# A change to a kernel

A Trainium2 kernel in raw Bass. Each change is traced through the code before it is run; then its result is given, and at the end why.

## The kernel

This version passes the check below. Parts that the changes do not touch are left out, as marked.

~~~python
from contextlib import ExitStack
import numpy as np
import concourse.bass as bass
from concourse import mybir
# ... lines 5 to 10 stand in the diff
P = 128
EPS = 1e-5
BIG = 2.0 ** 100
SLOPE = 0.2
TINY = 1e-16
class Step:
    def __init__(self, k, u, unroll, total):
        self.k, self.u, self.unroll, self.total = k, u, unroll, total
    def back(self, d):
        return Step(self.k, self.u - d, self.unroll, self.total)
    @property
    def n(self):
        return self.k * self.unroll + self.u
    def real(self):
        return not isinstance(self.k, int) or 0 <= self.n < self.total
    def first(self, count):
        return isinstance(self.k, int) and self.n < count
    def slot(self, ring):
# ... lines 29 to 45 stand in the diff
    E, RBF = edge_attr_64.shape
    NH0 = 8
    HD0 = H // NH0
    _, NH1, HD1 = a_l.shape
    HE = HD1 + 1
    NT = -(-N // P)
    NLAST = N - (NT - 1) * P
    COLS = 16
    NBLK = -(-E // (P * COLS))
    CC = NBLK * COLS
    REST = E - (NBLK - 1) * P * COLS
    RP, RR = REST // COLS, REST % COLS
    QUADS = CC // 4
    GJ = 2
    GE = GJ * P
    NG = (E + NT * (GE - 1)) // GE
    NG = -(-NG // 4) * 4
    NS = NG * GE
    MINUSED = -(-E // GE)
    REC = H + 4
    KVX = 3 * H
    ROW1 = NH1 * HE + NH1
# ... lines 68 to 70 left out
    kvx_dram = nc.dram_tensor("node_kvx", [N, KVX], F32, kind="Internal").ap()
    row1_dram = nc.dram_tensor("node_row1", [N, ROW1], F32, kind="Internal").ap()
    with ExitStack() as ctx:
        def sb(name, shape, dt=F32):
            return ctx.enter_context(nc.sbuf_tensor(name, shape, dt))
        def sem(name):
            return ctx.enter_context(nc.semaphore(name))
# ... lines 78 to 90 left out
        bqkv = sb("bqkv", [P, KVX])
# ... lines 92 to 97 left out
        gate_bc = sb("gate_bc", [P, 1])
# ... lines 99 to 104 left out
        work = sb("work", [P, NT * CC + NT * CC // 2])
        oh = work[:, NT * CC:].bitcast(BF16).rearrange("p (b c) -> p b c", b=NT)
        rank = work[:, 0:NT * CC].rearrange("p (b c) -> p b c", b=NT)
        acc0 = work[:, 0:NT * H].rearrange("p (t n) -> p t n", t=NT)
        acc1 = work[:, NT * H:NT * (H + NH1 * HE)].rearrange("p (t n) -> p t n", t=NT)
        hl = sb("hl", [P, NT, NH1])
        hrmax = sb("hrmax", [P, NT, NH1])
        mrun = sb("mrun", [P, NT, NH1])
# ... lines 113 to 116 left out
        tot_i = sb("tot_i", [P, NT], I32)
        nch = sb("nch", [P, NT])
        gend = sb("gend", [P, NT])
        off = sb("off", [P, NT])
# ... lines 121 to 127 stand in the diff
        at = [0]
        def carve(n):
            v = arena[:, at[0]:at[0] + n]
# ... lines 131 to 137 stand in the diff
        rbfT = carve(2 * 2 * P).rearrange("p (s c e) -> p s c e", s=2, c=2)
        hidT = carve(2 * 4 * 2 * P).rearrange("p (s m h e) -> p s m h e", s=2, m=2, h=2)
        recA = carve(4 * 4 * REC).rearrange("p (s c n) -> p s c n", s=4, c=4)
        src_i = carve(CC).bitcast(I32)
        dst_i = carve(CC).bitcast(I32)
# ... lines 143 to 148 left out
        recB = carve(8 * GJ * REC).rearrange("p (s c n) -> p s c n", s=8, c=GJ)
        kvx_g = carve(4 * GJ * KVX).rearrange("p (s c n) -> p s c n", s=4, c=GJ)
        prod = carve(GJ * H).rearrange("p (c n) -> p c n", c=GJ)
        msgP = carve(2 * GJ * H).rearrange("p (s c n) -> p s c n", s=2, c=GJ)
        msgA = carve(2 * GJ * H).rearrange("p (s c n) -> p s c n", s=2, c=GJ)
# ... lines 154 to 161 left out
        row1_g = carve(8 * GJ * ROW1).rearrange("p (s c n) -> p s c n", s=8, c=GJ)
        msg1 = carve(2 * GJ * NH1 * HE).rearrange("p (s c n) -> p s c n", s=2, c=GJ)
# ... lines 164 to 174 left out
        sc = sb("sc", [P, 2, GJ, NH0])
        smax = sb("smax", [P, GJ])
        pe_ = sb("pe_", [P, 2, GJ, NH0])
        psum_ = sb("psum_", [P, GJ])
        prec = sb("prec", [P, GJ])
        attn = sb("attn", [P, GJ, NH0])
# ... lines 181 to 187 stand in the diff
        es = sb("es", [P, GJ, NH1])
        em = sb("em", [P, 2, GJ, NH1])
        ew = sb("ew", [P, 2, GJ, NH1])
        ps = ctx.enter_context(nc.psum_tensor("ps", [P, 8, 512], F32))
        tr = (ps[:, 0, 0:2 * P], ps[:, 7, 0:2 * P])
        S = {}
        def s(name):
            if name not in S:
                S[name] = sem(name)
            return S[name]
# ... lines 198 to 203 stand in the diff
        def _(sp):
            def chunks(w):
                return w.rearrange("(c p) n -> p c n", p=P)
# ... lines 207 to 221 left out
            for i, v in enumerate((bk, bv, bq)):
                sp.dma_start(bqkv[:, i * H:(i + 1) * H], row_bc(v, H)).then_inc(s("w_in"), 16)
# ... lines 224 to 231 left out
            with nc.allow_non_contiguous_dma(reason="256 values, once"):
                sp.dma_start(b1_sb[:, :], b1.rearrange("(c p) -> p c", p=P)).then_inc(s("w_in"), 16)
            sp.dma_start(gate_bc[:, :], row_bc(gate, 1)).then_inc(s("w_in"), 16)
            def store_kvx(st):
                i = st.n
# ... lines 237 to 245 stand in the diff
            sp.wait_ge(s("zg_ready"), 1)
            def zero_group(st):
                g = sp.value_load(zg_i[0:1, bass.ds(st.n, 1)], min_val=0, max_val=NG + NT - 1)
# ... lines 249 to 256 stand in the diff
                    sp.wait_ge(s("rbf_used"), 4 * st.n - 4)
                sp.dma_start(rbf[:, st.slot(2), :, :],
                             edge_attr_64[bass.ds(st.n * (P * COLS), P * COLS), :].rearrange(
                                 "(p j) n -> p j n", j=COLS)).then_inc(s(f"rbf_in{st.slot(2)}"), 16)
            run(sp, NBLK - 1, 2, 0, load_rbf)
# ... lines 262 to 269 left out
            for r in range(4):
                sp.wait_ge(s(f"scattered{r}"), 16 * 4 * (QUADS // 4))
            def load_rec(st):
                if not st.first(8):
                    sp.wait_ge(s("rec_used"), st.n - 7)
# ... lines 275 to 278 left out
            def store_row1(st):
                i = st.n
                sp.wait_ge(s("hr_ready"), i + 1)
                rows = NLAST if isinstance(i, int) and i == NT - 1 else P
# ... lines 283 to 285 left out
            def store_out(st):
                i = st.n
                sp.wait_ge(s("out_ready"), i + 1)
                rows = NLAST if isinstance(i, int) and i == NT - 1 else P
                sp.dma_start(out[bass.ds(i * P, rows), :], outb[0:rows, st.slot(2), :]).then_inc(
# ... lines 291 to 295 left out
        def _(pool):
# ... lines 297 to 301 left out
                      allow_small_or_imprecise_dtypes=True).then_inc(s("iota"), 1)
            pool.iota(row_no[:, :], [[0, 1]], base=1, channel_multiplier=1,
                      allow_small_or_imprecise_dtypes=True).then_inc(s("iota"), 1)
# ... lines 305 to 310 stand in the diff
            def residual(st):
                i = st.n
                pool.wait_ge(s("h_ready"), i + 1)
                alone(pool)
                pool.tensor_tensor(xs[:, bass.ds(i, 1), :].rearrange("p a n -> p (a n)"),
                                   xs[:, bass.ds(i, 1), :].rearrange("p a n -> p (a n)"),
                                   hq[:, bass.ds(i, 1), :].rearrange("p a n -> p (a n)"), ALU.add).then_inc(
                                       s("xh"), 1)
                pool.wait_ge(s("xh"), i + 1)
                alone(pool)
                pool.tensor_tensor(xs[:, bass.ds(i, 1), :].rearrange("p a n -> p (a n)"),
                                   xs[:, bass.ds(i, 1), :].rearrange("p a n -> p (a n)"),
                                   bo_bc[:, :], ALU.add).then_inc(s("xhb"), 1)
# ... lines 324 to 345 stand in the diff
                        rec_dram[:, :], bass.IndirectOffsetOnAxis(ap=idxA[:, st.slot(4), c:c + 1], axis=0),
                        recA[:, st.slot(4), c, :], None, bounds_check=NS - 1, oob_is_err=False).then_inc(
                            s(f"scattered{st.slot(4)}"), 16)
            run(pool, QUADS, 4, 2, scatter)
            pool.memset(acc0[:, :, :], 0.0).then_inc(s("acc_zero"), 1)
# ... lines 351 to 358 stand in the diff
                pool.wait_ge(s("idxB_ready"), st.n + 1)
                if not st.first(4):
                    pool.wait_ge(s("rec_used"), st.n - 3)
                    pool.wait_ge(s("msgA_ready"), st.n - 3)
                alone(pool)
                for j in range(GJ):
                    pool.indirect_dma_start(
                        kvx_g[:, st.slot(4), j, :], None, kvx_dram[:, :],
                        bass.IndirectOffsetOnAxis(ap=idxB[:, st.slot(4), j:j + 1], axis=0)).then_inc(
                            s(f"kvx_in{st.slot(4)}"), 16)
            run(pool, NG, 8, 0, gather0)
            pool.wait_ge(s("acc0_done"), NG)
            for r in range(2):
# ... lines 372 to 374 left out
                pool.memset(v.rearrange("p (h d) -> p h d", d=HE)[:, :, HD1:HE], 1.0).then_inc(s("row1_one"), 1)
            def products(st):
# ... lines 377 to 380 left out
                heads = row1[:, r, 0:NH1 * HE].rearrange("p (h d) -> p h d", d=HE)[:, :, 0:HD1]
# ... lines 382 to 407 left out
        def _(act):
# ... lines 409 to 411 left out
            def relu_h(st):
                i = st.n
                act.activation(hq[:, bass.ds(i, 1), :].rearrange("p a n -> p (a n)"),
                               xs[:, bass.ds(i, 1), :].rearrange("p a n -> p (a n)"), ACT.Relu,
                               bias=nmr[:, bass.ds(i, 1)], scale=rstd[:, bass.ds(i, 1)]).then_inc(s("h_ready"), 1)
# ... lines 417 to 425 left out
            run(act, NT, 2, 0, lambda st: copy_xnT(st) if st.real() else None)
            act.wait_ge(s("pos_ready"), 1)
            def mlp(st):
                if st.real():
# ... lines 430 to 435 stand in the diff
                    if not st.first(2):
                        act.wait_ge(s("row_mm"), 2 * st.n - 2)
                    for m in range(2):
# ... lines 439 to 445 stand in the diff
                for j in range(GJ):
                    act.activation(away[:, r, j, :], iota1[:, :], ACT.Abs, bias=srcB[:, st.slot(4), j:j + 1],
                                   scale=-1.0).then_inc(away_ready, 1)
# ... lines 449 to 451 left out
                act.activation(oneh[:, r8, :, :], away[:, r, :, :], ACT.Relu, bias=1.0, scale=-1.0).then_inc(made, 1)
            act.wait_ge(s("acc_zero"), 4)
            def layer0(st):
                e = st.back(4)
                if e.real():
                    act.wait_ge(s("sc_ready"), e.n + 1)
                    if not e.first(2):
                        act.wait_ge(s("attn"), e.n - 1)
                    r = e.slot(2)
                    act.activation(pe_[:, r, :, :], sc[:, r, :, :], ACT.Exp, scale=float(HD0) ** -0.5).then_inc(
                        s("exp0"), 1)
                if st.real():
                    r, r8 = st.slot(4), st.slot(8)
# ... lines 465 to 490 left out
            def node1(st):
# ... lines 492 to 503 left out
                if st.real():
# ... lines 505 to 508 left out
                    act.copy(h2c[:, r, :], ps[:, 1 + r, 0:H]).then_inc(s("h2c"), 1)
            run(act, NT, 2, 1, node1)
            act.wait_ge(s("meta_s"), NG)
            def layer1(st):
                e = st.back(6)
                if e.real():
                    act.wait_ge(s("em"), e.n + 1)
# ... lines 516 to 518 left out
                    act.activation(ew[:, r, :, :], em[:, r, :, :], ACT.Exp).then_inc(s("exp1"), 1)
                e = st.back(4)
                if e.real():
# ... lines 522 to 528 stand in the diff
                    if not st.first(4):
                        old = st.back(4)
                        act.wait_ge(s(f"row1_in{old.slot(8)}"), 32 * old.turn(8) + 32)
                    m = meta_s[:, bass.ds(st.n, 1), :, :].rearrange("p a c n -> p (a c) n")
# ... lines 533 to 536 left out
                if c.real():
                    r = c.slot(2)
                    act.wait_ge(s("oneh_tr1"), c.n + 1)
                    if not c.first(2):
                        act.wait_ge(s("hr_mm"), c.n - 1)
                    act.activation(pen[:, r, :], tr[r], ACT.Copy, bias=-BIG, scale=BIG).then_inc(s("pen"), 1)
                    if not c.first(4):
                        act.wait_ge(s("hm_mm"), c.n - 3)
# ... lines 545 to 548 left out
        def _(dve):
# ... lines 550 to 558 left out
            def tile(t, i):
                return t[:, bass.ds(i, 1), :].rearrange("p a n -> p (a n)")
            def stats(name, source, ready):
# ... lines 562 to 567 left out
                for i in range(NT):
                    ins = dve.bn_aggr(mv[:, i, :], st6[:, i, :])
                link(ins)
            def rstds(n):
                dve.tensor_scalar(rstd[:, :], mv[:, :, 1], EPS, None, ALU.add).then_inc(s(f"var{n}"), 1)
                dve.wait_ge(s(f"std{n}"), 1)
                link(dve.reciprocal(rstd[:, :], rstd[:, :]))
                dve.scalar_tensor_tensor(nmr[:, :], mv[:, :, 0], -1.0, rstd[:, :], ALU.mult, ALU.mult).then_inc(
# ... lines 576 to 582 left out
            rstds(2)
            dve.wait_ge(s("w_in"), 16 * 19)
# ... lines 585 to 604 stand in the diff
            link(dve.tensor_copy(tile_f[:, :], part_i[:, :]))
            link(dve.tensor_single_scalar(part_i[:, :], src_i[:, :], P - 1, ALU.bitwise_and))
            dve.tensor_scalar(meta_in[:, :, 1], part_i[:, :], 1.0, None, ALU.add).then_inc(s("meta_in"), 1)
            dve.tensor_copy(meta_in[:, :, 2], dst_i[:, :]).then_inc(s("meta_in"), 1)
            dve.tensor_copy(meta_in[:, :, 0], cut_in[:, :]).then_inc(s("meta_in"), 1)
            for b in range(NT):
                ins = dve.tensor_scalar(oh[:, b, :], tile_f[:, :], float(b), None, ALU.is_equal)
# ... lines 612 to 627 left out
            link(dve.tensor_tensor(zg_f[:, 0:NT], zg_f[:, 0:NT], spare, ALU.subtract))
            link(dve.tensor_tensor(zg_f[:, 0:NT], zg_f[:, 0:NT], keep, ALU.mult))
            dve.tensor_tensor(zg_i[:, :], zg_f[:, 0:NT], spare, ALU.add).then_inc(s("zg_ready"), 1)
            cmp = rank[:, :, 0:NG]
            for b in range(NT):
# ... lines 633 to 639 stand in the diff
                                             ALU.add, ALU.max)
            link(ins)
            link(dve.tensor_tensor(rank[:, :, :], rank[:, :, :], oh[:, :, :], ALU.mult))
            link(dve.reduce_sum(pos_f[:, :], rank.rearrange("p b c -> p c b"), axis=AX.X))
            link(dve.tensor_scalar(tile_f[:, :], tile_f[:, :], float(NT) - 0.5, SKIP, ALU.is_gt, ALU.mult))
            dve.scalar_tensor_tensor(pos_i[:, :], pos_f[:, :], -1.0, tile_f[:, :], ALU.add, ALU.add).then_inc(
                s("pos_ready"), 1)
            def mlp(st):
# ... lines 648 to 655 left out
                if st.real():
                    r = st.slot(4)
                    if not st.first(4):
                        dve.wait_ge(s(f"scattered{r}"), 64 * st.turn(4))
                    dve.tensor_copy(recA[:, r, :, H:REC], meta_in[:, bass.ds(st.n * 4, 4), :]).then_inc(
                        s("metaA_ready"), 1)
                    for t in range(2):
                        dve.wait_ge(s("row_mm"), 2 * st.n + t + 1)
                        dve.tensor_tensor(recA[:, r, 2 * t:2 * t + 2, 0:H],
                                          ps[:, 5 + t, :].rearrange("p (c n) -> p c n", c=2),
                                          b2_bc[:, :].unsqueeze(1).to_broadcast([P, 2, H]),
                                          ALU.add).then_inc(s("recA_ready"), 1)
            dve.wait_ge(s("meta_in"), 3)
            run(dve, QUADS, 4, 2, mlp)
# ... lines 670 to 731 stand in the diff
                dve.tensor_tensor(tile(xs, i), tile(xs, i), ps[:, 1 + st.slot(2), 0:H], ALU.add).then_inc(s("x1"), 1)
            run(dve, NT, 2, 0, lambda st: node1(st) if st.real() else None)
            stats("x1", xs, s("x1"))
            rstds(3)
            def node2(st):
# ... lines 737 to 747 left out
                dve.reduce_sum(tile(hl, i), hal[:, r, :].rearrange("p (h d) -> p h d", d=HD1), axis=AX.X).then_inc(
                    s("hl_ready"), 1)
                dve.reduce_sum(row1[:, r, NH1 * HE:ROW1], har[:, r, :].rearrange("p (h d) -> p h d", d=HD1),
# ... lines 751 to 828 stand in the diff
            link(dve.reciprocal(den[:, :, :], den[:, :, :]))
            def finish(st):
                i, r = st.n, st.slot(2)
                if not st.first(2):
                    dve.wait_ge(s(f"out_stored{r}"), 16 * st.turn(2))
                ob = outb[:, r, :]
                dve.tensor_tensor(ob.rearrange("p (h d) -> p h d", d=HD1),
                                  tile(acc1, i).rearrange("p (h d) -> p h d", d=HE)[:, :, 0:HD1],
                                  tile(den, i).unsqueeze(2).to_broadcast([P, NH1, HD1]), ALU.mult).then_inc(
                                      s("out_div"), 1)
                dve.wait_ge(s("out_div"), i + 1)
                dve.tensor_tensor(ob, ob, tile(xs, i), ALU.add).then_inc(s("out_ready"), 1)
            run(dve, NT, 2, 0, lambda st: finish(st) if st.real() else None)
        @block.tensor
        def _(pe):
# ... lines 844 to 848 left out
            def node0(st):
                if st.real():
                    i, r = st.n, st.slot(2)
# ... lines 852 to 858 stand in the diff
                    i, r = st.n, st.slot(2)
                    pe.wait_ge(s("xnT"), i + 1)
                    if not st.first(2):
                        pe.wait_ge(s("q_ready"), i - 1)
                    for c in range(2):
                        pe.matmul(ps[:, 1 + r, :], xnT[:, r, c, :], wqkv[:, c, 0:2 * H], start=c == 0, stop=c == 1)
                    for c in range(2):
# ... lines 866 to 872 stand in the diff
            pe.matmul(ps[:, 5, NT:2 * NT], upper[:, :], cnt[:, :], start=True, stop=True).then_inc(s("cnt_mm"), 1)
            pe.wait_ge(s("q_ready"), NT)
            pe.wait_ge(s("pos_ready"), 1)
            def mlp8(k2, u):
                st = Step(k2, u, 8, QUADS)
# ... lines 878 to 889 left out
            def mlp_rest(st):
                st1 = st.back(1)
                if st1.real():
# ... lines 893 to 896 left out
                    for m in range(2):
                        for half in range(2):
                            rows = slice(half * RBF, (half + 1) * RBF)
                            ins = pe.matmul(ps[:, 1 + 2 * r + half, m * 256:m * 256 + 256],
# ... lines 901 to 905 left out
                if st2.real():
                    n, r = st2.n, st2.slot(2)
                    pe.wait_ge(s("hidT"), 2 * n + 2)
                    for t in range(2):
                        if not st2.first(1):
                            pe.wait_ge(s("recA_ready"), 2 * n + t - 1)
                        for half in range(2):
                            for m in range(2):
                                ins = pe.matmul(ps[:, 5 + t, half * H:(half + 1) * H],
# ... lines 915 to 921 left out
            def one_hot_T(st, made, copied, done):
                n, r, r8 = st.n, st.slot(2), st.slot(8)
# ... lines 924 to 927 left out
            def layer0(st):
# ... lines 929 to 932 left out
                if c.real():
                    n, r, r8 = c.n, c.slot(2), c.slot(8)
                    pe.wait_ge(s("rec_used"), n + 1)
                    if not c.first(2):
                        pe.wait_ge(s("acc0_done"), n - 1)
                    for j in range(GJ):
                        pe.matmul(ps[:, 3 + r, 0:H], oneh[:, r8, j, :], msgP[:, r, j, :], start=j == 0, stop=False)
                    pe.wait_ge(s("msgA_ready"), n + 1)
                    for j in range(GJ):
                        ins = pe.matmul(ps[:, 3 + r, 0:H], oneh[:, r8, j, :], msgA[:, r, j, :], start=False,
                                        stop=j == GJ - 1)
                    ins.then_inc(s("agg0_ready"), 1)
# ... lines 945 to 951 stand in the diff
                    for j in range(GJ):
# ... lines 953 to 959 stand in the diff
                    if st.real():
                        i, r = st.n, st.slot(2)
                        if tr_ready is not None:
                            pe.wait_ge(tr_ready, i + 1)
                        if not st.first(2):
                            pe.wait_ge(copied, i - 1)
                        v = src_of(st)
                        transposes(r, v[0], v[1], tr_done)
                    st = st.back(1)
                    if st.real():
                        i, r = st.n, st.slot(2)
                        pe.wait_ge(copied, i + 1)
                        if not st.first(2):
                            pe.wait_ge(bank_free, i - 1)
                        for c in range(2):
                            ins = pe.matmul(ps[:, 1 + r, 0:H], aT[:, r, c, :], w[:, c, :], start=c == 0, stop=c == 1)
                        ins.then_inc(mm_done, 1)
# ... lines 977 to 982 left out
            body = proj(transpose_acc, None, s("aT"), s("a_tr"), wo_sb, s("wo_mm"), s("x1"))
# ... lines 984 to 988 left out
            def layer1(st):
# ... lines 990 to 993 left out
                if c.real():
                    n, r, r4 = c.n, c.slot(2), c.slot(4)
# ... lines 996 to 999 left out
                    for j in range(GJ):
                        ins = pe.matmul(ps[:, 3 + r, j * 8:j * 8 + 8], onehT4[:, r4, j, :],
# ... lines 1002 to 1004 left out
                if d.real():
                    n, r, r8 = d.n, d.slot(2), d.slot(8)
# ... lines 1007 to 1009 left out
                    for j in range(GJ):
                        ins = pe.matmul(ps[:, 5 + r, 0:NH1 * HE], oneh[:, r8, j, :], msg1[:, r, j, :],
# ... lines 1012 to 1014 left out
                if b.real():
                    n, r, r8 = b.n, b.slot(2), b.slot(8)
# ... lines 1017 to 1020 left out
                    for j in range(GJ):
# ... lines 1022 to 1025 left out
                        ins = pe.matmul(bank.rearrange("p (h e) -> p h e", h=NH1), ident_b[:, :],
# ... lines 1027 to 1055 left out
~~~

## The check

Each version is built for the chip and then run in the instruction-level simulator with its race detector on. The run must end, and the outputs must be finite and agree with the reference within bounds. A version can fail by a data race, a semaphore race, a deadlock, NaN or inf, wrong values, a read of memory that it has not written, or a refusal by the build. The simulator fills memory that was never written with NaN and refuses most reads of bytes that still belong to an earlier tile. The race detector takes semaphore waits and drains, with what follows from them, as order. Queue order serves between TensorE's matmuls and transposes, except in the row-tile case below; on another engine it does not order a compute instruction's write after an earlier compute instruction's read, whatever the distance. It also counts as data races, when nothing orders them, two engines on one PSUM bank and 32-partition quadrant, reads included; two matmuls from different row tiles of one tiling mode into one bank and quadrant; and two Pool instructions in which different Q7 cores both read or both write the same 16 partitions, the cores being counted from each operand's start partition. A wait on an engine's compute instruction covers its earlier compute instructions. Most reads of SBUF or PSUM bytes last written under another tensor's name are refused, padding included.

## Change 1, to the kernel above

~~~diff
--- before.py
+++ after.py
@@ -5,6 +5,8 @@
 ALU = mybir.AluOpType
 ACT = mybir.ActivationFunctionType
 AX = mybir.AxisListType
+DVE = mybir.EngineType.DVE
+PE = mybir.EngineType.PE
 F32 = mybir.dt.float32
 BF16 = mybir.dt.bfloat16
 I32 = mybir.dt.int32
@@ -29,17 +31,21 @@
         return self.u % ring
     def turn(self, ring):
         return self.k * (self.unroll // ring) + self.u // ring
-def run(eng, total, unroll, lag, body):
-    head = -(-(lag + max(unroll, 4)) // unroll) * unroll
-    tail = total // unroll * unroll
-    for t in range(min(head, tail)):
-        body(Step(t // unroll, t % unroll, unroll, total))
+def run(eng, total, unroll, lag, body, block=None):
+    head = min(-(-(lag + max(unroll, 4)) // unroll), total // unroll)
+    tail = total // unroll
+    def turn(k, steps):
+        if block is not None:
+            block(k)
+        for u in range(steps):
+            body(Step(k, u, unroll, total))
+    for k in range(head):
+        turn(k, unroll)
     if tail > head:
-        with eng.Fori(head // unroll, tail // unroll) as k:
-            for u in range(unroll):
-                body(Step(k, u, unroll, total))
-    for t in range(max(tail, min(head, tail)), total + lag):
-        body(Step(t // unroll, t % unroll, unroll, total))
+        with eng.Fori(head, tail) as k:
+            turn(k, unroll)
+    for k in range(tail, -(-(total + lag) // unroll)):
+        turn(k, min(unroll, total + lag - k * unroll))
 def gnn_kernel(nc, x, src, dst, edge_attr_64, edge_weight, w1, b1, w2, b2, ln_w, ln_b, wq, bq, wk, bk,
                wv, bv, wo, bo, gate, W, a_l, a_r, out):
     N, H = x.shape
@@ -121,7 +127,7 @@
         zg_f = sb("zg_f", [P, 3 * NT])
         zg_i = sb("zg_i", [P, NT], I32)
         gt_f = sb("gt_f", [P, NG])
-        gt_i = sb("gt_i", [P, NG], I32)
+        gt_i = sb("gt_i", [P, 8 + NG + 8], I32)
         meta_s = sb("meta_s", [P, NG, GJ, 2])
         arena_n = 13056
         arena = sb("arena", [P, arena_n])
@@ -131,7 +137,7 @@
             at[0] += n
             assert at[0] <= arena_n, at[0]
             return v
-        kvx_st = carve(2 * KVX).rearrange("p (s n) -> p s n", s=2)
+        kvx_st = carve(4 * KVX).rearrange("p (s n) -> p s n", s=4)
         xnT = carve(2 * H).rearrange("p (s c e) -> p s c e", s=2, c=2)
         at[0] = 0
         rbf = carve(2 * COLS * RBF).rearrange("p (s c n) -> p s c n", s=2, c=COLS)
@@ -181,7 +187,7 @@
         gmax = sb("gmax", [P, NH1])
         zz = sb("zz", [P, NH1])
         hm = sb("hm", [P, 4, 2 * NH1])
-        mdiff = sb("mdiff", [P, 2, NH1])
+        mdiff = sb("mdiff", [P, 8, NH1])
         mscale = sb("mscale", [P, 8, NH1])
         ez = sb("ez", [P, GJ, NH1])
         el = sb("el", [P, GJ, NH1])
@@ -198,6 +204,11 @@
         block = ctx.enter_context(nc.Block())
         def alone(eng):
             eng.sem_inc(s("waited_" + ("pool" if eng is nc.gpsimd else "dve")), 1)
+        def tiles_of(eng, k, lag):
+            _, values = nc.values_load_multi_w_load_instructions(
+                gt_i[0:1, bass.ds(k * 8 + (8 - lag), 8)], engines=(eng,), min_val=0, max_val=NT - 1,
+                skip_runtime_bounds_check_because="the table's values are bounded by the minimum with NT - 1")
+            return values
         def row_bc(v, n):
             return v.partition_broadcast(P)
         @block.sync
@@ -237,9 +248,9 @@
                 sp.wait_ge(s("xn_ready"), i + 1)
                 sp.wait_ge(s("kv_ready"), i + 1)
                 rows = NLAST if isinstance(i, int) and i == NT - 1 else P
-                sp.dma_start(kvx_dram[bass.ds(i * P, rows), :], kvx_st[0:rows, st.slot(2), :]).then_inc(
-                    s(f"kvx_out{st.slot(2)}"), 16)
-            run(sp, NT, 2, 0, lambda st: store_kvx(st) if st.real() else None)
+                sp.dma_start(kvx_dram[bass.ds(i * P, rows), :], kvx_st[0:rows, st.slot(4), :]).then_inc(
+                    s(f"kvx_out{st.slot(4)}"), 16)
+            run(sp, NT, 4, 0, lambda st: store_kvx(st) if st.real() else None)
             sp.wait_ge(s("const"), 3)
             sp.dma_start(rec_dram[MINUSED * GE:NS, :].rearrange("(g p j) n -> p g (j n)", p=P, j=GJ),
                          zrows[:, :].unsqueeze(1).to_broadcast([P, NG - MINUSED, GJ * REC])).then_inc(s("zeroed"), 16)
@@ -249,8 +260,8 @@
                 sp.dma_start(rec_dram[bass.ds(g * GE, GE), :].rearrange("(p j) n -> p (j n)", j=GJ),
                              zrows[:, :]).then_inc(s("zeroed"), 16)
             run(sp, NT, 1, 0, zero_group)
-            sp.wait_ge(s("kvx_out0"), 16 * (NT - NT // 2))
-            sp.wait_ge(s("kvx_out1"), 16 * (NT // 2))
+            for r in range(4):
+                sp.wait_ge(s(f"kvx_out{r}"), 16 * ((NT - r + 3) // 4))
             sp.wait_ge(s("q_ready"), NT)
             def load_rbf(st):
                 if not st.first(2):
@@ -305,6 +316,7 @@
             pool.iota(iota_g[:, :], [[1, NG]], base=0, channel_multiplier=0,
                       allow_small_or_imprecise_dtypes=True).then_inc(s("iota"), 1)
             pool.memset(ones[:, :], 1.0).then_inc(s("const"), 1)
+            pool.memset(gt_i[:, :], 0).then_inc(s("gt_fill"), 1)
             pool.memset(zrows[:, :], 0.0).then_inc(s("const"), 1)
             pool.memset(meta_in[:, :, :], 0.0).then_inc(s("const"), 1)
             pool.wait_ge(s("w_in"), 16 * 19)
@@ -324,22 +336,21 @@
             run(pool, NT, 1, 0, residual)
             def affine(st):
                 i = st.n
-                xn = kvx_st[:, st.slot(2), 2 * H:3 * H]
+                xn = kvx_st[:, st.slot(4), 2 * H:3 * H]
                 pool.wait_ge(s("xn_norm"), i + 1)
                 alone(pool)
                 pool.tensor_tensor(xn, xn, lnw_bc[:, :], ALU.mult).then_inc(s("xn_w"), 1)
                 pool.wait_ge(s("xn_w"), i + 1)
                 alone(pool)
                 pool.tensor_tensor(xn, xn, lnb_bc[:, :], ALU.add).then_inc(s("xn_ready"), 1)
-            run(pool, NT, 2, 0, lambda st: affine(st) if st.real() else None)
+            run(pool, NT, 4, 0, lambda st: affine(st) if st.real() else None)
             pool.wait_ge(s("zeroed"), 16 * (NT + 1))
             def scatter(st):
                 st = st.back(2)
                 if not st.real():
                     return
                 pool.wait_ge(s("idxA_ready"), st.n + 1)
-                pool.wait_ge(s("metaA_ready"), st.n + 1)
-                pool.wait_ge(s("recA_ready"), 2 * st.n + 2)
+                pool.wait_ge(s("rows_cut"), st.n + 1)
                 alone(pool)
                 for c in range(4):
                     pool.indirect_dma_start(
@@ -351,8 +362,8 @@
             pool.memset(acc1[:, :, :], 0.0).then_inc(s("acc_zero"), 1)
             pool.memset(hrmax[:, :, :], -BIG).then_inc(s("acc_zero"), 1)
             pool.memset(mrun[:, :, :], -BIG).then_inc(s("acc_zero"), 1)
-            pool.wait_ge(s("kvx_out0"), 16 * (NT - NT // 2))
-            pool.wait_ge(s("kvx_out1"), 16 * (NT // 2))
+            for r in range(4):
+                pool.wait_ge(s(f"kvx_out{r}"), 16 * ((NT - r + 3) // 4))
             for r in range(4):
                 pool.wait_ge(s(f"scattered{r}"), 16 * 4 * (QUADS // 4))
             def gather0(st):
@@ -430,6 +441,15 @@
                     if not st.first(4):
                         act.wait_ge(s(f"scattered{st.slot(4)}"), 64 * st.turn(4))
                     act.copy(idxA[:, st.slot(4), :], pos_i[:, bass.ds(st.n * 4, 4)]).then_inc(s("idxA_ready"), 1)
+                c = st.back(2)
+                if c.real():
+                    act.wait_ge(s("metaA_ready"), c.n + 1)
+                    for t in range(2):
+                        act.wait_ge(s("recA_ready"), 2 * c.n + t + 1)
+                        for i in (2 * t, 2 * t + 1):
+                            row = recA[:, c.slot(4), i, :]
+                            ins = act.activation(row[:, 0:H], row[:, 0:H], ACT.Copy, scale=row[:, H:H + 1])
+                    ins.then_inc(s("rows_cut"), 1)
                 st = st.back(1)
                 if st.real():
                     act.wait_ge(s("hid_mm"), st.n + 1)
@@ -439,7 +459,7 @@
                         bank = 1 + 2 * st.slot(2)
                         act.activation(hidT[:, st.slot(2), m, :, :], ps[:, bank:bank + 2, m * 256:m * 256 + 256],
                                        ACT.Silu, bias=b1_sb[:, m:m + 1]).then_inc(s("hidT"), 1)
-            run(act, QUADS, 4, 1, mlp)
+            run(act, QUADS, 4, 2, mlp)
             def one_hot(st, src_ready, away_ready, made, used):
                 n, r, r8 = st.n, st.slot(2), st.slot(8)
                 act.wait_ge(src_ready, n + 1)
@@ -522,7 +542,7 @@
                     act.wait_ge(s("mdiff"), e.n + 1)
                     if not e.first(8):
                         act.wait_ge(s("acc1_scaled"), e.n - 7)
-                    act.activation(mscale[:, e.slot(8), :], mdiff[:, e.slot(2), :], ACT.Exp).then_inc(
+                    act.activation(mscale[:, e.slot(8), :], mdiff[:, e.slot(8), :], ACT.Exp).then_inc(
                         s("mscale"), 1)
                 if st.real():
                     r = st.slot(4)
@@ -585,20 +605,20 @@
             dve.wait_ge(s("xh"), NT)
             def node0(st):
                 if st.real():
-                    i, r = st.n, st.slot(2)
-                    if not st.first(2):
-                        dve.wait_ge(s(f"kvx_out{r}"), 16 * st.turn(2))
+                    i, r = st.n, st.slot(4)
+                    if not st.first(4):
+                        dve.wait_ge(s(f"kvx_out{r}"), 16 * st.turn(4))
                     dve.tensor_scalar(kvx_st[:, r, 2 * H:3 * H], tile(hq, i), rstd[:, bass.ds(i, 1)],
                                       nmr[:, bass.ds(i, 1)], ALU.mult, ALU.add).then_inc(s("xn_norm"), 1)
-                st = st.back(1)
+                st = st.back(3)
                 if st.real():
                     i, r = st.n, st.slot(2)
                     dve.wait_ge(s("qkv_mm"), i + 1)
-                    dve.tensor_tensor(kvx_st[:, r, 0:2 * H], ps[:, 1 + r, :], bqkv[:, 0:2 * H], ALU.add).then_inc(
-                        s("kv_ready"), 1)
+                    dve.tensor_tensor(kvx_st[:, st.slot(4), 0:2 * H], ps[:, 1 + r, :], bqkv[:, 0:2 * H],
+                                      ALU.add).then_inc(s("kv_ready"), 1)
                     dve.tensor_tensor(tile(hq, i), ps[:, 3 + r, 0:H], bqkv[:, 2 * H:3 * H], ALU.add).then_inc(
                         s("q_ready"), 1)
-            run(dve, NT, 2, 1, node0)
+            run(dve, NT, 4, 3, node0)
             dve.wait_ge(s("edges_in"), 16 * 9)
             dve.wait_ge(s("const"), 3)
             link(dve.tensor_single_scalar(part_i[:, :], src_i[:, :], 7, ALU.arith_shift_right))
@@ -633,7 +653,8 @@
                 ins = dve.tensor_scalar(cmp[:, b, :], iota_g[:, :], gend[:, b:b + 1], None, ALU.is_ge)
             link(ins)
             link(dve.reduce_sum(gt_f[:, :], cmp.rearrange("p b g -> p g b"), axis=AX.X))
-            dve.tensor_scalar(gt_i[:, :], gt_f[:, :], float(NT - 1), None, ALU.min).then_inc(s("gt_ready"), 1)
+            dve.wait_ge(s("gt_fill"), 1)
+            dve.tensor_scalar(gt_i[:, 8:8 + NG], gt_f[:, :], float(NT - 1), None, ALU.min).then_inc(s("gt_ready"), 1)
             dve.wait_ge(s("gt_ready"), 1)
             for b in range(NT):
                 ins = dve.tensor_tensor_scan(rank[:, b, :], oh[:, b, :], oh[:, b, :], off[:, b:b + 1],
@@ -670,62 +691,63 @@
             dve.wait_ge(s("acc_zero"), 4)
             def heads(v):
                 return v.rearrange("p c (h d) -> p c h d", d=HD0)
+            tiles = {}
+            def tiles0(k):
+                tiles[7] = tiles_of(DVE, k, 7)
             def layer0(st):
-                a = st.back(3)
-                if a.real():
-                    r, r4, r8, n = a.slot(2), a.slot(4), a.slot(8), a.n
-                    dve.wait_ge(s("qe_ready"), n + 1)
-                    dve.wait_ge(s(f"kvx_in{r4}"), 32 * a.turn(4) + 32)
-                    dve.tensor_tensor(prod[:, :, :], ps[:, 1 + r, :].rearrange("p (c n) -> p c n", c=GJ),
-                                      kvx_g[:, r4, :, 0:H], ALU.mult).then_inc(s("qk"), 1)
-                    dve.wait_ge(s("qk"), n + 1)
-                    if not a.first(2):
-                        dve.wait_ge(s("exp0"), n - 1)
-                    dve.reduce_sum(sc[:, r, :, :], heads(prod), axis=AX.X).then_inc(s("qk_sum"), 1)
-                    dve.wait_ge(s(f"rec_in{r8}"), 16 * a.turn(8) + 16)
-                    dve.wait_ge(s("qk_sum"), n + 1)
-                    dve.tensor_tensor(sc[:, r, :, :], sc[:, r, :, :],
-                                      recB[:, r8, :, H:H + 1].to_broadcast([P, GJ, NH0]), ALU.mult).then_inc(
-                                          s("qk_cut"), 1)
-                    dve.wait_ge(s("qk_cut"), n + 1)
-                    dve.reduce_max(smax[:, :], sc[:, r, :, :], axis=AX.X).then_inc(s("qk_max"), 1)
-                    dve.wait_ge(s("qk_max"), n + 1)
-                    dve.tensor_tensor(sc[:, r, :, :], sc[:, r, :, :],
+                a, b, c = st.back(3), st.back(5), st.back(7)
+                if a.real():
+                    ra, na = a.slot(2), a.n
+                    dve.wait_ge(s("qe_ready"), na + 1)
+                    dve.wait_ge(s(f"kvx_in{a.slot(4)}"), 32 * a.turn(4) + 32)
+                    dve.tensor_tensor(prod[:, :, :], ps[:, 1 + ra, :].rearrange("p (c n) -> p c n", c=GJ),
+                                      kvx_g[:, a.slot(4), :, 0:H], ALU.mult).then_inc(s("qk"), 1)
+                if b.real():
+                    rb, nb = b.slot(2), b.n
+                    xn_b, v_b = kvx_g[:, b.slot(4), :, 2 * H:3 * H], kvx_g[:, b.slot(4), :, H:2 * H]
+                    if not b.first(2):
+                        dve.wait_ge(s("agg0_ready"), nb - 1)
+                    dve.tensor_tensor(msgP[:, rb, :, :], recB[:, b.slot(8), :, 0:H], xn_b, ALU.mult).then_inc(
+                        s("rec_used"), 1)
+                    dve.wait_ge(s("exp0"), nb + 1)
+                    dve.reduce_sum(psum_[:, :], pe_[:, rb, :, :], axis=AX.X).then_inc(s("psum"), 1)
+                if a.real():
+                    dve.wait_ge(s("qk"), na + 1)
+                    dve.reduce_sum(sc[:, ra, :, :], heads(prod), axis=AX.X).then_inc(s("qk_sum"), 1)
+                if b.real():
+                    dve.wait_ge(s("psum"), nb + 1)
+                    dve.reciprocal(prec[:, :], psum_[:, :]).then_inc(s("prec"), 1)
+                if c.real():
+                    acc = tile(acc0, tiles[7][st.u])
+                    if not b.real():
+                        dve.wait_ge(s("acc0_done"), c.n)
+                    dve.wait_ge(s("agg0_ready"), c.n + 1)
+                    dve.tensor_tensor(acc, acc, ps[:, 3 + c.slot(2), 0:H], ALU.add).then_inc(s("acc0_done"), 1)
+                if a.real():
+                    dve.wait_ge(s(f"rec_in{a.slot(8)}"), 16 * a.turn(8) + 16)
+                    dve.wait_ge(s("qk_sum"), na + 1)
+                    dve.tensor_tensor(sc[:, ra, :, :], sc[:, ra, :, :],
+                                      recB[:, a.slot(8), :, H:H + 1].to_broadcast([P, GJ, NH0]),
+                                      ALU.mult).then_inc(s("qk_cut"), 1)
+                if b.real():
+                    dve.wait_ge(s("prec"), nb + 1)
+                    dve.scalar_tensor_tensor(attn[:, :, :], pe_[:, rb, :, :], gate_bc[:, 0:1],
+                                             prec[:, :].unsqueeze(2).to_broadcast([P, GJ, NH0]),
+                                             ALU.mult, ALU.mult).then_inc(s("attn"), 1)
+                if a.real():
+                    dve.wait_ge(s("qk_cut"), na + 1)
+                    dve.reduce_max(smax[:, :], sc[:, ra, :, :], axis=AX.X).then_inc(s("qk_max"), 1)
+                if b.real():
+                    dve.wait_ge(s("attn"), nb + 1)
+                    dve.tensor_tensor(heads(msgA[:, rb, :, :]), heads(v_b),
+                                      attn[:, :, :].unsqueeze(3).to_broadcast([P, GJ, NH0, HD0]),
+                                      ALU.mult).then_inc(s("msgA_ready"), 1)
+                if a.real():
+                    dve.wait_ge(s("qk_max"), na + 1)
+                    dve.tensor_tensor(sc[:, ra, :, :], sc[:, ra, :, :],
                                       smax[:, :].unsqueeze(2).to_broadcast([P, GJ, NH0]), ALU.subtract).then_inc(
                                           s("sc_ready"), 1)
-                b = st.back(5)
-                if b.real():
-                    r, r4, r8, n = b.slot(2), b.slot(4), b.slot(8), b.n
-                    if not b.first(2):
-                        dve.wait_ge(s("agg0_ready"), n - 1)
-                    for j in range(GJ):
-                        ins = dve.scalar_tensor_tensor(msgP[:, r, j, :], recB[:, r8, j, 0:H],
-                                                       recB[:, r8, j, H:H + 1], kvx_g[:, r4, j, 2 * H:3 * H],
-                                                       ALU.mult, ALU.mult)
-                    ins.then_inc(s("rec_used"), 1)
-                    dve.wait_ge(s("exp0"), n + 1)
-                    dve.reduce_sum(psum_[:, :], pe_[:, r, :, :], axis=AX.X).then_inc(s("psum"), 1)
-                    dve.wait_ge(s("psum"), n + 1)
-                    dve.reciprocal(prec[:, :], psum_[:, :]).then_inc(s("prec"), 1)
-                    dve.wait_ge(s("prec"), n + 1)
-                    if not b.first(1):
-                        dve.wait_ge(s("msgA_ready"), n)
-                    dve.scalar_tensor_tensor(attn[:, :, :], pe_[:, r, :, :], gate_bc[:, 0:1],
-                                             prec[:, :].unsqueeze(2).to_broadcast([P, GJ, NH0]),
-                                             ALU.mult, ALU.mult).then_inc(s("attn"), 1)
-                    dve.wait_ge(s("attn"), n + 1)
-                    dve.tensor_tensor(heads(msgA[:, r, :, :]), heads(kvx_g[:, r4, :, H:2 * H]),
-                                      attn[:, :, :].unsqueeze(3).to_broadcast([P, GJ, NH0, HD0]),
-                                      ALU.mult).then_inc(s("msgA_ready"), 1)
-                c = st.back(7)
-                if c.real():
-                    t = dve.value_load(gt_i[0:1, bass.ds(c.n, 1)], min_val=0, max_val=NT - 1)
-                    dve.wait_ge(s("agg0_ready"), c.n + 1)
-                    if not c.first(1):
-                        dve.wait_ge(s("acc0_done"), c.n)
-                    dve.tensor_tensor(tile(acc0, t), tile(acc0, t), ps[:, 3 + c.slot(2), 0:H], ALU.add).then_inc(
-                        s("acc0_done"), 1)
-            run(dve, NG, 8, 7, layer0)
+            run(dve, NG, 8, 7, layer0, tiles0)
             def node1(st):
                 i = st.n
                 dve.wait_ge(s("wo_mm"), i + 1)
@@ -751,78 +773,74 @@
                                axis=AX.X).then_inc(s("hr_ready"), 1)
             run(dve, NT, 2, 0, lambda st: node2(st) if st.real() else None)
             dve.wait_ge(s("hl_ready"), NT)
+            def tiles1(k):
+                tiles[3] = tiles_of(DVE, k, 3)
+                tiles[8] = tiles_of(DVE, k, 8)
             def layer1(st):
-                a = st.back(3)
-                if a.real():
-                    n, r, r4 = a.n, a.slot(2), a.slot(4)
-                    t = dve.value_load(gt_i[0:1, bass.ds(n, 1)], min_val=0, max_val=NT - 1)
-                    dve.wait_ge(s("hr_mm"), n + 1)
-                    if not a.first(1):
-                        dve.wait_ge(s("hrmax"), n)
+                a, b, c, d = st.back(3), st.back(5), st.back(6), st.back(8)
+                if a.real():
+                    na, ta = a.n, tiles[3][st.u]
+                    m_a = hm[:, a.slot(4), NH1:2 * NH1]
+                    dve.wait_ge(s("hr_mm"), na + 1)
                     dve.tensor_reduce(gmax[:, :], ps[:, 1:3, :].rearrange(
                         "p j (h e) -> p h j e", h=NH1), AX.XY, ALU.max).then_inc(s("gmax"), 1)
-                    if not a.first(4):
-                        dve.wait_ge(s("hm_mm"), n - 3)
-                    dve.tensor_copy(hm[:, r4, 0:NH1], tile(hl, t)).then_inc(s("hm_hl"), 1)
-                    dve.wait_ge(s("gmax"), n + 1)
-                    dve.tensor_tensor(tile(hrmax, t), tile(hrmax, t), gmax[:, :], ALU.max).then_inc(s("hrmax"), 1)
-                    dve.wait_ge(s("hrmax"), n + 1)
-                    dve.tensor_tensor(zz[:, :], tile(hrmax, t), tile(hl, t), ALU.add).then_inc(s("zz"), 1)
-                    dve.wait_ge(s("zz"), n + 1)
-                    dve.scalar_tensor_tensor(hm[:, r4, NH1:2 * NH1], zz[:, :], SLOPE, zz[:, :],
-                                             ALU.mult, ALU.max).then_inc(s("hm_ready"), 1)
-                    dve.wait_ge(s("hm_ready"), n + 1)
-                    if not a.first(2):
-                        dve.wait_ge(s("mscale"), n - 1)
-                    if not a.first(1):
-                        dve.wait_ge(s("mrun"), n)
-                    dve.tensor_tensor(mdiff[:, r, :], tile(mrun, t), hm[:, r4, NH1:2 * NH1],
-                                      ALU.subtract).then_inc(s("mdiff"), 1)
-                    dve.wait_ge(s("mdiff"), n + 1)
-                    alone(dve)
-                    dve.tensor_copy(tile(mrun, t), hm[:, r4, NH1:2 * NH1]).then_inc(s("mrun"), 1)
-                d = st.back(8)
+                    dve.tensor_copy(hm[:, a.slot(4), 0:NH1], tile(hl, ta)).then_inc(s("hm_hl"), 1)
+                if b.real():
+                    nb, rb = b.n, b.slot(2)
+                    hme = ps[:, 3 + rb, 0:2 * GJ * NH1].rearrange("p (c n) -> p c n", c=GJ)
+                    dve.wait_ge(s("hm_mm"), nb + 1)
+                    dve.tensor_tensor(ez[:, :, :], hme[:, :, 0:NH1], row1_g[:, b.slot(8), :, NH1 * HE:ROW1],
+                                      ALU.add).then_inc(s("ez"), 1)
+                if a.real():
+                    dve.wait_ge(s("gmax"), na + 1)
+                    dve.tensor_tensor(tile(hrmax, ta), tile(hrmax, ta), gmax[:, :], ALU.max).then_inc(s("hrmax"), 1)
+                if b.real():
+                    dve.wait_ge(s("ez"), nb + 1)
+                    dve.scalar_tensor_tensor(el[:, :, :], ez[:, :, :], SLOPE, ez[:, :, :], ALU.mult,
+                                             ALU.max).then_inc(s("el"), 1)
+                if a.real():
+                    dve.wait_ge(s("hrmax"), na + 1)
+                    dve.tensor_tensor(zz[:, :], tile(hrmax, ta), tile(hl, ta), ALU.add).then_inc(s("zz"), 1)
+                if b.real():
+                    dve.wait_ge(s("el"), nb + 1)
+                    dve.tensor_tensor(es[:, :, :], el[:, :, :], hme[:, :, NH1:2 * NH1], ALU.subtract).then_inc(
+                        s("es"), 1)
+                if a.real():
+                    dve.wait_ge(s("zz"), na + 1)
+                    dve.scalar_tensor_tensor(m_a, zz[:, :], SLOPE, zz[:, :], ALU.mult, ALU.max).then_inc(
+                        s("hm_ready"), 1)
+                if b.real():
+                    dve.wait_ge(s("es"), nb + 1)
+                    dve.tensor_scalar(em[:, rb, :, :], es[:, :, :], 0.0, None, ALU.min).then_inc(s("em"), 1)
                 if d.real():
-                    n, r = d.n, d.slot(2)
-                    t = dve.value_load(gt_i[0:1, bass.ds(n, 1)], min_val=0, max_val=NT - 1)
-                    dve.wait_ge(s("mscale"), n + 1)
-                    if not d.first(1):
-                        dve.wait_ge(s("acc1_done"), n)
-                    at1 = tile(acc1, t)
-                    dve.tensor_tensor(at1.rearrange("p (h d) -> p h d", d=HE), at1.rearrange("p (h d) -> p h d", d=HE),
+                    acc = tile(acc1, tiles[8][st.u])
+                    if not b.real():
+                        dve.wait_ge(s("acc1_done"), d.n)
+                    dve.wait_ge(s("mscale"), d.n + 1)
+                    dve.tensor_tensor(acc.rearrange("p (h d) -> p h d", d=HE), acc.rearrange("p (h d) -> p h d", d=HE),
                                       mscale[:, d.slot(8), :].unsqueeze(2).to_broadcast([P, NH1, HE]),
                                       ALU.mult).then_inc(s("acc1_scaled"), 1)
-                    dve.wait_ge(s("acc1_scaled"), n + 1)
-                    dve.wait_ge(s("agg1_ready"), n + 1)
-                    dve.tensor_tensor(at1, at1, ps[:, 5 + r, 0:NH1 * HE], ALU.add).then_inc(s("acc1_done"), 1)
-                c = st.back(6)
+                if a.real():
+                    dve.wait_ge(s("hm_ready"), na + 1)
+                    dve.tensor_tensor(mdiff[:, a.slot(8), :], tile(mrun, ta), m_a, ALU.subtract).then_inc(
+                        s("mdiff"), 1)
+                if d.real():
+                    dve.wait_ge(s("agg1_ready"), d.n + 1)
                 if c.real():
-                    n, r, r8 = c.n, c.slot(2), c.slot(8)
-                    dve.wait_ge(s("exp1"), n + 1)
-                    if not c.first(2):
-                        dve.wait_ge(s("agg1_ready"), n - 1)
-                    dve.tensor_tensor(msg1[:, r, :, :].rearrange("p c (h d) -> p c h d", d=HE),
-                                      row1_g[:, r8, :, 0:NH1 * HE].rearrange("p c (h d) -> p c h d", d=HE),
-                                      ew[:, r, :, :].unsqueeze(3).to_broadcast([P, GJ, NH1, HE]),
+                    dve.wait_ge(s("exp1"), c.n + 1)
+                    dve.tensor_tensor(msg1[:, c.slot(2), :, :].rearrange("p c (h d) -> p c h d", d=HE),
+                                      row1_g[:, c.slot(8), :, 0:NH1 * HE].rearrange("p c (h d) -> p c h d", d=HE),
+                                      ew[:, c.slot(2), :, :].unsqueeze(3).to_broadcast([P, GJ, NH1, HE]),
                                       ALU.mult).then_inc(s("msg1_ready"), 1)
-                b = st.back(5)
-                if b.real():
-                    n, r, r8 = b.n, b.slot(2), b.slot(8)
-                    dve.wait_ge(s("hm_mm"), n + 1)
-                    hme = ps[:, 3 + r, 0:2 * GJ * NH1].rearrange("p (c n) -> p c n", c=GJ)
-                    dve.tensor_tensor(ez[:, :, :], hme[:, :, 0:NH1], row1_g[:, r8, :, NH1 * HE:ROW1],
-                                      ALU.add).then_inc(s("ez"), 1)
-                    dve.wait_ge(s("ez"), n + 1)
-                    dve.scalar_tensor_tensor(el[:, :, :], ez[:, :, :], SLOPE, ez[:, :, :], ALU.mult,
-                                             ALU.max).then_inc(s("el"), 1)
-                    dve.wait_ge(s("el"), n + 1)
-                    dve.tensor_tensor(es[:, :, :], el[:, :, :], hme[:, :, NH1:2 * NH1], ALU.subtract).then_inc(
-                        s("es"), 1)
-                    dve.wait_ge(s("es"), n + 1)
-                    if not b.first(2):
-                        dve.wait_ge(s("exp1"), n - 1)
-                    dve.tensor_scalar(em[:, r, :, :], es[:, :, :], 0.0, None, ALU.min).then_inc(s("em"), 1)
-            run(dve, NG, 8, 8, layer1)
+                if a.real():
+                    dve.wait_ge(s("mdiff"), na + 1)
+                if d.real():
+                    dve.wait_ge(s("acc1_scaled"), d.n + 1)
+                    dve.tensor_tensor(acc, acc, ps[:, 5 + d.slot(2), 0:NH1 * HE], ALU.add).then_inc(
+                        s("acc1_done"), 1)
+                if a.real():
+                    dve.tensor_copy(tile(mrun, ta), m_a).then_inc(s("mrun"), 1)
+            run(dve, NG, 8, 8, layer1, tiles1)
             dve.wait_ge(s("acc1_done"), NG)
             accv = acc1.rearrange("p t (h d) -> p t h d", d=HE)
             link(dve.tensor_scalar(den[:, :, :], accv[:, :, :, HD1], TINY, None, ALU.add))
@@ -852,7 +870,7 @@
                     pe.wait_ge(s("xn_ready"), i + 1)
                     if not st.first(2):
                         pe.wait_ge(s("xnT"), i - 1)
-                    xn = kvx_st[:, r, 2 * H:3 * H]
+                    xn = kvx_st[:, st.slot(4), 2 * H:3 * H]
                     transposes(r, xn[:, 0:P], xn[:, P:2 * P], s("xn_tr"))
                 st = st.back(1)
                 if st.real():
@@ -866,7 +884,7 @@
                         ins = pe.matmul(ps[:, 3 + r, 0:H], xnT[:, r, c, :], wqkv[:, c, 2 * H:3 * H],
                                         start=c == 0, stop=c == 1)
                     ins.then_inc(s("qkv_mm"), 1)
-            run(pe, NT, 2, 1, node0)
+            run(pe, NT, 4, 1, node0)
             pe.wait_ge(s("cnt_ready"), 1)
             pe.wait_ge(s("const"), 3)
             pe.matmul(ps[:, 5, 0:NT], ones[:, :], cnt[:, :], start=True, stop=True)
@@ -945,7 +963,7 @@
                 b = st.back(2)
                 if b.real():
                     n, r = b.n, b.slot(2)
-                    t = pe.value_load(gt_i[0:1, bass.ds(n, 1)], min_val=0, max_val=NT - 1)
+                    t = q_tiles[0][st.u]
                     pe.wait_ge(s("onehT0"), n + 1)
                     if not b.first(2):
                         pe.wait_ge(s("qk"), n - 1)
@@ -953,7 +971,10 @@
                         ins = pe.matmul(ps[:, 1 + r, j * H:(j + 1) * H], onehT[:, r, j, :],
                                         hq[:, bass.ds(t, 1), :].rearrange("p a n -> p (a n)"), start=True, stop=True)
                     ins.then_inc(s("qe_ready"), 1)
-            run(pe, NG, 8, 7, layer0)
+            q_tiles = {}
+            def tiles0(k):
+                q_tiles[0] = tiles_of(PE, k, 2)
+            run(pe, NG, 8, 7, layer0, tiles0)
             pe.wait_ge(s("acc0_done"), NG)
             def proj(src_of, tr_ready, copied, tr_done, w, mm_done, bank_free):
                 def body(st):
~~~

### Trace

1. Hunks in order.
- Names `DVE` and `PE` are added.
- `run` is rewritten in whole turns, with a `block(k)` callback.
- `gt_i` grows to `8 + NG + 8`; `kvx_st` goes from 2 to 4 slots; `mdiff` from 2 to 8 slots; `tiles_of` is new.
- SP, Pool, DVE and PE node loops over `kvx_st` use unroll 4, with semaphores `kvx_out0..3`.
- Pool clears `gt_i` (`gt_fill`); `scatter` waits on `rows_cut`.
- ACT scales `recA` rows in place and `mlp` lag becomes 2; it reads `mdiff` by slot 8.
- DVE writes `gt_i[:, 8:8+NG]`; `layer0` and `layer1` are interleaved, with several waits removed.
- PE takes query tiles from `q_tiles`.

2. `run`. With total NG, unroll 8 and lag 7, `head` = ceil(15/8) = 2 turns, so the loop starts at step 16. For `back(7)`, n is at least 9, so `first(8)` is rightly false. With lag 8 it is n ≥ 8, still right. With unroll 4 and lag 3, head = 2, and 8-3 = 5 ≥ 4. The tail runs to exactly total+lag steps through `min(unroll, total + lag - k * unroll)`. The step sequence matches the old one.

3. `kvx_st` space. It is 4*768 = 3072 words if H = 256 (from `ps[:, 1 + r, :]` holding 2H), and `xnT` adds 512, making 3584. These now lie over `rbf` (2048), `rbfT` (1024) and the start of `hidT`. Could an MLP write land early? `load_rbf` comes after all four `kvx_out` waits and `q_ready` NT; `rbfT` and `hidT` follow from loaded `rbf`. `q_ready` follows the matmuls that read `xnT`. The overlap is ordered.

4. `kvx_st` counts. For NT = 5, slot 0 gets (5+3)//4 = 2 stores and slot 3 gets (5-3+3)//4 = 1, both right. DVE step 4 waits `kvx_out0` ≥ 16, tile 0's store. Tile 0's `kv_ready` came at step 3 (`back(3)`), so no cycle. PE's qkv for tile i needs `q_ready` i-1, given by DVE step i+1, which needs only tile i-2's matmul. The write of `tile(hq, i)` at step i+3 follows its read through `xn_norm`, Pool, PE and `qkv_mm`.

5. `gt_i`. Pool clears the whole table; DVE waits `gt_fill` before writing 8..8+NG. DVE loads after `gt_ready`; PE waits `pos_ready`, which DVE raises after waiting on `gt_ready`. Index for step u is `k*8 + 8 - lag + u`, that is 8 + (n - lag), the right tile. First turn at lag 7 starts at column 1, zero padding that was written.

6. Does the last turn stay inside? For NG = 8m, the last k is m: lag 2 ends at 8m+14, lag 3 at 8m+13, lag 8 at 8m+8, within 8m+16. For NG = 8m+4 the last k is m+1: PE lag 2 would span 8m+14..8m+22 against a size of 8m+20, and lag 3 ends at 8m+21. That would be out of bounds. `NG = -(-NG // 4) * 4` permits both remainders, and E and N are not in the printed lines. This remains an open risk, not a shown fault.

7. ACT `rows_cut`. It waits `metaA_ready` c+1 and `recA_ready` 2c+2 before scaling, so `row[:, H:H+1]` is `cut_in` and the rows are written. Scale is a [P,1] SBUF pointer, which the Trainium skill allows for ACTIVATE. One increment on the fourth instruction covers all four. DVE rewrites the slot only after `scattered`. Cycle check: ACT step t waits on recA(t-2), which needs hidT(t-2), made at ACT step t-1. At step t ≥ 4 it waits for scatter t-4, whose `rows_cut` came at step t-2. No cycle appears. The `msgP` product loses its cut factor exactly because the records already carry it.

8. DVE `layer0` at step 20: a=17, b=15, c=13. The check takes semaphore waits and drains, with what follows from them, as order, and VectorE's queue order does not serve, so each dropped wait needs a cover.
- `prod` overwrite: the previous step waited `qk_sum` 17.
- `sc[ra]` overwrite against ACT's read of item 15: `exp0` nb+1 = 16 is waited just before.
- `psum_` and `prec` overwrites: the previous step waited `prec` 15 and `attn` 15.
- `attn` overwrite, formerly `msgA_ready` n: `psum` 16 is an increment issued after the previous msgA multiply, so its wait covers that.
- `smax` overwrite: `qk` 18 was issued after the previous subtract.
- `acc` read after the previous add: `psum` 16 covers; without b the code waits `acc0_done`.
- `msgP` and `msgA` against PE: `agg0_ready` nb-1.

9. `layer0` progress. DVE step t waits agg0(t-7), whose msgA came at DVE step t-2; ACT's exponent for t-4 needs `sc_ready` from DVE step t-1. Nothing printed that DVE step t waits for depends on the later half of that step.

10. DVE `layer1` at step 20: a=17, b=15, c=14, d=12.
- `hm` slot overwrite, formerly `hm_mm` n-3 = 14: the previous step's b=14 waited `hm_mm` 15.
- `gmax`, `ez`, `el`, `zz`, `hrmax`: the previous step waited on each reader's increment.
- `es` overwrite: `ez` 16 was issued after the previous `em`.
- `em[rb]`, formerly `exp1` 14: the previous c=13 waited 14.
- `mdiff` slot 17%8 against ACT's read of item 9: needs `mscale` 10; d waited 13.
- `mrun` read: `gmax` 18 was issued after the previous copy; the write follows `mdiff` 18.
- `msg1`, formerly `agg1_ready` 13: d waited 13 just before.
- `acc1`: `ez` 16 covers the previous add; the second add waits `acc1_scaled`.

11. The early trips. At na=4 the previous b is 1, so `hm_mm` 2 was waited where 1 is needed. At c=2, d=0 waits `agg1_ready` 1. At na=8, d=3 waits `mscale` 4 where 1 is needed. At the tail, when b ends, d uses `acc1_done`. These hold too.

12. `layer1` progress. hm_mm(t-5) needs `hm_ready` from DVE step t-2; exp1(t-6) needs `em` from step t-1; mscale(t-8) needs `mdiff` from step t-5. PE's lags and some PE bank waits are left out, but the printed DVE sides allow progress. The removed `alone(dve)` only incremented a counter; no printed wait reads it.

13. Weighing. No printed line gives a certain fault. The riskiest new access is the final `tiles_of` window; for NG a multiple of 8, `8 + NG + 8` closes it, while NG ≡ 4 modulo 8 would bring a refusal or an out-of-bounds read. The removed waits are all covered by increments already waited on. The forecast is a pass, tempered by the unseen sizes.

Verdict before the run: it passes the check (chance of passing: 69 in 100).

### Result

The version passed the check.

## Why change 1 passed

A near version failed with a data race:

~~~text
RaceCondition: Single-core race (core 0)
READ(work) without proper synchronization with prior op WRITE(work) which is DVE instruction #3252, but this READ is only synchronized with DVE instructions through #3251.
Prior Instruction I-4322 : DVE TensorTensor out=[dt.float32@work_set:R[DVE_tmp_4327][[15600, 128], [1, 256]]] in=[dt.float32@work_set:R[DVE_tmp_4327][[15600, 128], [1, 256]], dt.float32@ps_set+1536:[[4096, 128], [1, 256]]] op=AluOpType.add  update:S[acc0_done]++1
[cut]
~~~

From that version to this one:

~~~diff
--- before.py
+++ after.py
@@ -720,4 +720,6 @@
                 if c.real():
                     acc = tile(acc0, tiles[7][st.u])
+                    if not b.real():
+                        dve.wait_ge(s("acc0_done"), c.n)
                     dve.wait_ge(s("agg0_ready"), c.n + 1)
                     dve.tensor_tensor(acc, acc, ps[:, 3 + c.slot(2), 0:H], ALU.add).then_inc(s("acc0_done"), 1)
@@ -813,4 +815,6 @@
                 if d.real():
                     acc = tile(acc1, tiles[8][st.u])
+                    if not b.real():
+                        dve.wait_ge(s("acc1_done"), d.n)
                     dve.wait_ge(s("mscale"), d.n + 1)
                     dve.tensor_tensor(acc.rearrange("p (h d) -> p h d", d=HE), acc.rearrange("p (h d) -> p h d", d=HE),
@@ -821,5 +825,4 @@
                     dve.tensor_tensor(mdiff[:, a.slot(8), :], tile(mrun, ta), m_a, ALU.subtract).then_inc(
                         s("mdiff"), 1)
-                    dve.tensor_copy(tile(mrun, ta), m_a).then_inc(s("mrun"), 1)
                 if d.real():
                     dve.wait_ge(s("agg1_ready"), d.n + 1)
@@ -830,8 +833,12 @@
                                       ew[:, c.slot(2), :, :].unsqueeze(3).to_broadcast([P, GJ, NH1, HE]),
                                       ALU.mult).then_inc(s("msg1_ready"), 1)
+                if a.real():
+                    dve.wait_ge(s("mdiff"), na + 1)
                 if d.real():
                     dve.wait_ge(s("acc1_scaled"), d.n + 1)
                     dve.tensor_tensor(acc, acc, ps[:, 5 + d.slot(2), 0:NH1 * HE], ALU.add).then_inc(
                         s("acc1_done"), 1)
+                if a.real():
+                    dve.tensor_copy(tile(mrun, ta), m_a).then_inc(s("mrun"), 1)
             run(dve, NG, 8, 8, layer1, tiles1)
             dve.wait_ge(s("acc1_done"), NG)
~~~

The place most easily broken is the tail of `layer0`. Between adds, a later DVE increment that is waited on covers the previous `acc0` add: `attn` in the same step, or `psum` in the next. For an add made after `b` has ended, neither exists. Then only `if not b.real():` with `dve.wait_ge(s("acc0_done"), c.n)` orders the next add after it.

The near version lacked those lines. Its message names an add on `work` with `update:S[acc0_done]++1` and `ps_set+1536`, which is bank 3, so an even item. The first uncovered pair is likely item NG-1 reading after item NG-2: the add of NG-3 is still covered by the last `attn` wait. NG is a multiple of 4, so NG-2 is even, which fits.

The rule comes from the check: on VectorE a read after a write needs a wait or an explicit drain, or what follows from them. The message applies it.

Two more differing lines close places that the near run did not report (not run): `acc1_done` for `acc1` after `b` ends, and the `mdiff` wait that now stands before the moved `mrun` copy. The check's rule that queue order does not order a write after an earlier read calls for that wait.

On a chip. No chip run of this version is shown, and a pass in the simulator leaves that open.

The trace in hindsight. The forecast was right. Steps 8, 10 and 11 decided it, naming the three lines: "without b the code waits `acc0_done`", "the write follows `mdiff` 18", "d uses `acc1_done`".

Step 3 is false in "`rbfT` (1024)": `carve(2 * 2 * P)` is 512, so the 3584 words reach 1024 into `hidT`. The ordering it cites still serves.

Step 4 is false in "needs only tile i-2's matmul": DVE step i+1 first waits for the store of tile i-3. That tile's `kv_ready` comes at step i, so no cycle follows.

Step 7 is false in "`recA_ready` 2c+2 before scaling" for rows 0 and 1: they are scaled after 2c+1, and only rows 2 and 3 wait for 2c+2. Each count covers the rows it guards, so the conclusion stands.

The window doubt of step 6 is settled for the tested size only. Step 13 ranked that window riskiest; the near run points to the tail add. Step 12 rested on PE lines left out.

To carry over. When interleaving pipeline stages lets one stage's waits cover another's VectorE accumulator, check the tail trips where the covering stage has ended, and find the explicit wait between successive read-modify-writes there.
